# A change to a kernel

A Trainium2 kernel in raw Bass. Each change is traced through the code before it is run; then its result is given, and at the end why.

## The inputs

From the reference program:

~~~python
kernel_name = 'mk_seq_preln_d1_jaxref_r8_678c91'
~~~

The reference program's inputs, by name, type and shape:

~~~text
L0_attn_x: float32 [4, 512, 128]
L0_attn_wq: float32 [128, 128]
L0_attn_w_down: float32 [128, 64]
L0_attn_wk_up: float32 [64, 128]
L0_attn_wv_up: float32 [64, 128]
L0_attn_wo: float32 [128, 128]
L0_ffn_gate_w: float32 [8, 128]
L0_ffn_expert_bias: float32 [8]
L0_ffn_w1: float32 [8, 128, 352]
L0_ffn_w2: float32 [8, 352, 128]
L0_ffn_w3: float32 [8, 128, 352]
~~~

## The kernel

This version passes the check below. Parts that the changes do not touch are left out, as marked.

~~~python
from contextlib import ExitStack
import numpy as np
import concourse.bass as bass
from concourse import mybir
F32 = mybir.dt.float32
BF16 = mybir.dt.bfloat16
U32 = mybir.dt.uint32
I32 = mybir.dt.int32
ALU = mybir.AluOpType
ACT = mybir.ActivationFunctionType
AXX = mybir.AxisListType.X
P = 128
NB, T, E = 4, 512, 128
H = 16
D = E // H
L = E // 2
PAGE = 32
NPAGE = T // PAGE
QT = T // P
NT = NB * QT
EPS = 1e-5
SCALE = 1.0 / float(np.sqrt(D))
PARTS = 3
STEP = 4
MASKS = PARTS * D
SHIFT_ROW = STEP * MASKS
ROWS = SHIFT_ROW + PARTS
BIG = 2.0 ** 126
HG = 4
NHG = H // HG
NU = NB * NHG
RING = 3
VR = 16
AUG = 32
NE, HID = 8, 352
HJ = [(0, 128), (128, 128), (256, 96)]
HP = 3 * P
REGION = NB * T + P
EARLY = (2 * (NB - 1) * T - NE * (P - 1)) // P // 4 * 4
PADS = T + P
NBLK = (2 * NB * T + NE * (P - 1)) // P
LATE = NBLK - EARLY
LATE_ROOM = LATE + -LATE % 4
YRING = 8
ROW = E + 1
NOWHERE = 1 << 20
UNITS = ([(3, a, 1) for a in range(HG)] + [(2, a, 1) for a in range(HG)] + [(1, a, 2) for a in range(0, HG, 2)] + [(0, 0, HG)])
NM = len(UNITS)
def by_dimension(w):
    v = np.asarray(w).reshape(w.shape[0], H, D // 2, 2)
    own = v.transpose(0, 2, 3, 1).reshape(w.shape[0], E)
    swapped = v[..., ::-1].transpose(0, 2, 3, 1).reshape(w.shape[0], E)
    return np.stack([own, swapped], 1)
def weights(wq, w_down, wk_up, wv_up, wo, gate_w):
    return {
        "l_wq": np.ascontiguousarray(by_dimension(wq).reshape(E, 2 * E)),
        "l_wkv": np.ascontiguousarray(np.concatenate(
            [np.asarray(w_down).T, by_dimension(wk_up).reshape(L, 2 * E), np.asarray(wv_up)], 1)),
        "l_wo": np.ascontiguousarray(np.asarray(wo)),
        "l_gate": np.ascontiguousarray(np.asarray(gate_w).T),
    }
def constants():
# ... lines 63 to 76 left out
    return {
        "c_rope": rope.reshape(P, 2 * T),
        "c_krows": np.tile(k_rows, (1, H)).astype(bf),
        "c_ones": np.ones((PARTS, H * T), np.float32).astype(bf),
        "c_qrows": np.tile(q_rows, (1, H)).astype(bf),
        "c_eye": np.eye(P, dtype=np.float32),
        "c_eye16": np.eye(P).astype(bf),
        "c_count": np.stack([np.triu(np.ones((P, P)), 1), np.ones((P, P))], 1).astype(bf),
        "c_expert": np.tile(np.stack([np.arange(NE), REGION * np.arange(NE)]).astype(np.float32), (P, 1, 1)),
        "c_table": np.concatenate([
            np.repeat(np.arange(LATE_ROOM), NE), np.tril(np.ones((NE, NE))).ravel(), REGION * np.arange(NE + 1),
            P * np.arange(LATE_ROOM), np.tile(8.0 ** np.arange(4), LATE_ROOM // 4)]).astype(np.float32)[None],
        "c_dest": ((np.arange(2)[None, None] * P + np.arange(P)[:, None, None]) * NT
                   + np.arange(NT)[None, :, None]).astype(np.int32),
        "c_pad": pad,
    }
def build_block(nc, x, expert_bias, w1, w2, w3, out, l_wq, l_wkv, l_wo, l_gate,
                c_rope, c_krows, c_ones, c_qrows, c_eye, c_eye16, c_count, c_expert, c_table, c_dest, c_pad):
    ds = bass.ds
    with ExitStack() as ctx:
        def sb(name, shape, dt=F32):
            return ctx.enter_context(nc.sbuf_tensor(name, shape, dt))
        def ps(name, shape, dt=F32):
            return ctx.enter_context(nc.psum_tensor(name, shape, dt))
        def sem(name):
            return ctx.enter_context(nc.semaphore(name))
        q_dram = nc.dram_tensor("q_dram", (NB, PARTS, P, T), BF16, kind="Internal").ap()
        k_dram = nc.dram_tensor("k_dram", (NB, PARTS, PARTS, P, T), BF16, kind="Internal").ap()
        rows_dram = nc.dram_tensor("rows_dram", ((NE + 1) * REGION, ROW), F32, kind="Internal").ap()
        y_dram = nc.dram_tensor("y_dram", (2 * NB * T, E), F32, kind="Internal").ap()
        stack = sb("stack", [P, 2, RING, H * T], BF16)
        q_stack, k_stack = stack[:, 0], stack[:, 1]
        x_sb = sb("x_sb", [P, NT, E])
        xn = sb("xn", [P, QT, E])
        split_area = sb("split_area", [P, 4, T])
        v_aug = sb("v_aug", [P, 2, QT * H * VR + VR])
        work = sb("work", [P, 8 * T])
        rope = sb("rope", [P, 2, T])
        parts = sb("parts", [P, 2, 2, PARTS, T], BF16)
# ... lines 116 to 135 left out
        SR = PARTS * HG * QT
# ... lines 137 to 154 left out
        place = sb("place", [P, 2, QT], U32)
        prob = work[:, :].rearrange("p (s g t) -> p s g t", s=2, g=HG)
        q_area = work[:, 0:4 * T].rearrange("p (k t) -> p k t", k=4)
        wkv = work[0:L, 4 * T:4 * T + 4 * E]
        SEQ = H * T // 2
        area = stack[:, :, :, :].rearrange("p w r n -> p (w r n)").bitcast(F32)
        place_of = lambda w, r: area[:, (w * RING + r) * SEQ:(w * RING + r + 1) * SEQ]
        w13 = [place_of(w, 1)[:, 0:NE * HID].rearrange("p (e n) -> p e n", e=NE) for w in range(2)]
        w2_sb = place_of(0, 2)[:, 0:NE * 3 * E].rearrange("p (e j n) -> p e j n", e=NE, j=3)
        y_sb = place_of(0, 0).rearrange("p (k t e) -> p k t e", k=2, e=E)
        assert max(NE * HID, NE * 3 * E, 2 * NT * E) <= SEQ
        block_area, cut = place_of(1, 2), [0]
        def of_block_area(*dims):
            a = cut[0]
            cut[0] += int(np.prod(dims))
            assert cut[0] <= SEQ
            return block_area[:, a:cut[0]].rearrange("p (s n) -> p s n", s=dims[0])
        blk = of_block_area(4, ROW)
        blkT = of_block_area(2, P)
# ... lines 174 to 176 left out
        y_rows = of_block_area(YRING, E)
        where = of_block_area(YRING, 1).bitcast(U32)
# ... lines 179 to 207 left out
        bank_filled, bank_read = sem("bank_filled"), sem("bank_read")
# ... lines 209 to 212 left out
        taken_ready, rows_ready, place_ready = sem("taken_ready"), sem("rows_ready"), sem("place_ready")
        best_found, rows_counted = sem("best_found"), sem("rows_counted")
        rows_sent = sem("rows_sent")
        table_step, table_ready = sem("table_step"), sem("table_ready")
        blk_loaded = [sem(f"blk_loaded{k}") for k in range(4)]
        where_done, blkT_ps, blkT_copied = sem("where_done"), sem("blkT_ps"), sem("blkT_copied")
        up_done, gate_done, hid_done = sem("up_done"), sem("gate_done"), sem("hid_done")
        hidT_ps, hidT_copied, down_done, y_ready = sem("hidT_ps"), sem("hidT_copied"), sem("down_done"), sem("y_ready")
        y_sent = [sem(f"y_sent{k}") for k in range(YRING)]
        y_loaded = [sem(f"y_loaded{b}") for b in range(NB)]
        y_added, out_ready, out_saved = sem("y_added"), sem("out_ready"), sem("out_saved")
        block = ctx.enter_context(nc.Block())
        x_tiles = x.rearrange("b (t p) e -> p (b t) e", p=P)
        out_tiles = out.rearrange("b (t p) e -> p (b t) e", p=P)
        def tiles(b):
            return slice(QT * b, QT * (b + 1))
        def filled(what, n):
            return BANK_USE[what, n] + 1
        def chain_parts(c):
            b = chain_batch(c)
            return parts[:, b % 2, chain_which(c)]
        def save_part(queue, b, w, part):
            if w == 0:
                queue.dma_start(q_dram[b, part], parts[:, b % 2, 0, part, :]).then_inc(parts_saved[b][0], 16)
            else:
                own = parts[:, b % 2, 1, part, :].unsqueeze(1).to_broadcast([P, PARTS, T])
                queue.dma_start(k_dram[b, part].rearrange("k p t -> p k t"), own).then_inc(parts_saved[b][1], 16)
        def load_stack(queue, b, w, cols, loaded):
            for j in range(PARTS):
                src = (q_dram[b], k_dram[b, j])[w].rearrange("k (d h) t -> (k d) (h t)", d=D)
                to = (q_stack, k_stack)[w][j:SHIFT_ROW:STEP, b % RING, cols]
                queue.dma_start(to, src[:, cols]).then_inc(loaded, 16)
        every, first, others = slice(0, H * T), slice(0, HG * T), slice(HG * T, H * T)
        y_tok = y_dram.rearrange("(k p t) e -> p k t e", k=2, t=NT)
        def load_results(queue, b):
            if b < 2:
                for k in range(YRING):
                    queue.wait_ge(y_sent[k], 16 * len(range(k, NBLK, YRING)))
            queue.dma_start(y_sb[:, :, tiles(b), :], y_tok[:, :, tiles(b), :]).then_inc(y_loaded[b], 16)
        @block.sync
        def _(sp):
            sp.dma_start(x_sb[:, tiles(0), :], x_tiles[:, tiles(0), :]).then_inc(x_loaded[0], 16)
            sp.dma_start(wkv, l_wkv).then_inc(wkv_loaded, 16)
            sp.dma_start(x_sb[:, tiles(1), :], x_tiles[:, tiles(1), :]).then_inc(x_loaded[1], 16)
            def mask_rows(r):
                sp.dma_start(q_stack[PARTS:SHIFT_ROW:STEP, r, :], c_qrows).then_inc(rows_loaded[r], 16)
                sp.dma_start(k_stack[PARTS:SHIFT_ROW:STEP, r, :], c_krows).then_inc(rows_loaded[r], 16)
                sp.dma_start(k_stack[SHIFT_ROW:ROWS, r, :], c_ones).then_inc(rows_loaded[r], 16)
            mask_rows(0)
            for part in range(PARTS):
# ... lines 263 to 266 left out
            load_stack(sp, 0, 0, others, stack_loaded[0])
            sp.dma_start(x_sb[:, tiles(2), :], x_tiles[:, tiles(2), :]).then_inc(x_loaded[2], 16)
            mask_rows(1)
            def load_shift(u):
                b, hg = divmod(u, NHG)
                sp.wait_ge(bank_read, filled("shift", u))
                to = q_stack[SHIFT_ROW:ROWS, b % RING, hg * HG * T:(hg + 1) * HG * T]
                sp.dma_start(to.rearrange("k (c q) -> k c q", q=P), shiftT[:, u % 2, :]).then_inc(shift_loaded[u % 2], 16)
            for u in range(NU):
# ... lines 276 to 282 left out
                    if u == LOAD_AFTER[c]:
                        if b >= RING:
                            sp.wait_ge(pv_done, QT * NHG * (b - RING + 1))
                        sp.wait_ge(parts_saved[b][w], 16 * PARTS)
                        load_stack(sp, b, w, every, stack_loaded[b])
                if u == 0:
                    sp.dma_start(x_sb[:, tiles(3), :], x_tiles[:, tiles(3), :]).then_inc(x_loaded[3], 16)
                if u == 1:
                    mask_rows(2)
                    sp.dma_start(rows_dram[NE * REGION:NE * REGION + P, :], c_pad[0:P, :]).then_inc(pad_saved, 16)
                if u == 2:
                    for dst, src in ((wo_sb[:], l_wo), (gwT[:], l_gate),
                                     (bias_sb[:], expert_bias.unsqueeze(0).to_broadcast([P, NE])),
                                     (count[:], c_count), (expert[:], c_expert), (table_in[:], c_table), (dest[:], c_dest)):
                        sp.dma_start(dst, src).then_inc(r_loaded, 16)
            def pad(e):
                sp.wait_ge(rows_counted, 1)
                row = sp.value_load(free_row[0:1, e:e + 1], min_val=e * REGION, max_val=(e + 1) * REGION - PADS)
                sp.dma_start(rows_dram[ds(row, PADS), :], c_pad).then_inc(pad_saved, 16)
            def load_block(n):
                if n in FIRST_OF_TABLE:
                    i = FIRST_OF_TABLE.index(n)
                    sp.wait_ge(table_ready, 2 * i + 1)
                    sp.wait_ge(rows_sent, 16 * 2 * QT * (NB - 1 + i))
                if n >= 4:
                    sp.wait_ge(blkT_ps, n - 3)
                    sp.wait_ge(where_done, n - 3)
                row = sp.value_load(first_rows[0:1, n:n + 1], min_val=0, max_val=NE * REGION)
                sp.dma_start(blk[:, n % 4, :], rows_dram[ds(row, P), :]).then_inc(blk_loaded[n % 4], 16)
            for e in range(NE):
                pad(e)
            for n in range(4):
                load_block(n)
            for what, n in LAST_STEPS:
                if what == "turn blk" and n + 4 < NBLK:
                    load_block(n + 4)
            for b in (0, 2):
                load_results(sp, b)
            for b in range(NB):
                sp.wait_ge(out_ready, b + 1)
                sp.dma_start(out_tiles[:, tiles(b), :], x_sb[:, tiles(b), :]).then_inc(out_saved, 16)
            sp.wait_ge(out_saved, 16 * NB)
        @block.gpsimd
        def _(pool):
            nc.gpsimd.memset(half[:], -0.5).then_inc(half_set, 1)
            def deviation(b):
                pool.wait_ge(half_set, 1)
                pool.wait_ge(var_done, b + 1)
                nc.gpsimd.tensor_tensor(rstd[:, tiles(b)], veps[:, tiles(b)], half[:], ALU.pow).then_inc(rstd_done, 1)
            def normalise(b):
                pool.wait_ge(rstd_done, b + 1)
                if b == 1:
                    pool.wait_ge(xT_ps, 1)
                else:
                    pool.wait_ge(bank_filled, filled("x", b - 1))
                for j in range(QT):
                    t = b * QT + j
                    nc.gpsimd.tensor_scalar(xn[:, j], x_sb[:, t], moments[:, t, 0:1], rstd[:, t:t + 1],
                                            ALU.subtract, ALU.mult).then_inc(xn_ready, 1)
            rotated, rest = split_area[:, 2], split_area[:, 3]
            def add_products(c):
                if c == 0:
                    pool.wait_ge(rope_read, 2)
                else:
                    pool.wait_ge(bank_read, filled("project", 2 * c + 3))
                if c:
                    pool.wait_ge(rest_done, c)
                    pool.wait_ge(part0_done, c)
                nc.gpsimd.tensor_tensor(rotated, split_area[:, 0], split_area[:, 1], ALU.add).then_inc(sum_done, 1)
            def take_part0(c):
                pool.wait_ge(sum_done, c + 1)
                pool.wait_ge(part0_done, c + 1)
                if c:
                    pool.wait_ge(part2_done, c)
                nc.gpsimd.tensor_tensor(rest, rotated, chain_parts(c)[:, 0], ALU.subtract).then_inc(rest_done, 1)
            def take_part1(c):
                pool.wait_ge(rest_done, c + 1)
                pool.wait_ge(part1_done, c + 1)
                nc.gpsimd.tensor_tensor(chain_parts(c)[:, 2], rest, chain_parts(c)[:, 1], ALU.subtract).then_inc(part2_done, 1)
            def split(c):
                add_products(c)
                take_part0(c)
                take_part1(c)
            def second_deviation(b):
                pool.wait_ge(var2, b + 1)
                nc.gpsimd.tensor_tensor(rstd[:, 0:QT], veps[:, 0:QT], half[:], ALU.pow).then_inc(rstd2, 1)
            def second_norm(b):
                pool.wait_ge(rstd2, b + 1)
                if b:
                    pool.wait_ge(bank_filled, filled("turn", b - 1))
                    pool.wait_ge(rows_ready, 2 * QT * b)
                for j in range(QT):
                    nc.gpsimd.tensor_scalar(xn2[:, j], x_sb[:, b * QT + j, :], moments[:, j, 0:1], rstd[:, j:j + 1],
                                            ALU.subtract, ALU.mult).then_inc(xn2_ready, 1)
            def send_rows(m):
                b, j = divmod(m, QT)
                pool.wait_ge(place_ready, b + 1)
                if m == QT * (NB - 1):
                    pool.wait_ge(pad_saved, 16 * (NE + 1))
                for k in range(2):
                    pool.wait_ge(rows_ready, 2 * m + k + 1)
                    nc.gpsimd.indirect_dma_start(
                        out=rows_dram, out_offset=bass.IndirectOffsetOnAxis(ap=place[:, k, j:j + 1], axis=0),
                        in_=rows[:, k, j, :], in_offset=None).then_inc(rows_sent, 16)
            deviation(0)
            deviation(1)
# ... lines 389 to 395 left out
                normalise(b)
                split(2 * b - 1)
                split(2 * b)
            for b in range(NB - 1):
                second_deviation(b)
                if b < NORMS_BY_POOL:
                    second_norm(b)
                for j in range(QT):
                    send_rows(QT * b + j)
            def send_result(n):
                k = n % YRING
                pool.wait_ge(where_done, n + 1)
                pool.wait_ge(y_ready, n + 1)
                nc.gpsimd.indirect_dma_start(
                    out=y_dram, out_offset=bass.IndirectOffsetOnAxis(ap=where[:, k, :], axis=0),
                    in_=y_rows[:, k, :], in_offset=None, bounds_check=2 * NB * T - 1,
                    oob_is_err=False).then_inc(y_sent[k], 16)
            for what, n in LAST_STEPS:
                if what == "out":
                    second_deviation(n)
                elif what == "send":
                    send_rows(n)
                elif what == "down":
                    send_result(n)
        @block.scalar
        def _(act):
            act.dma_start(eye[:], c_eye).then_inc(eye_loaded, 16)
            act.dma_start(w_proj[:, 0:2, :].rearrange("p i e -> p (i e)"), l_wq).then_inc(wq_loaded, 16)
            act.dma_start(rope[:].rearrange("p k t -> p (k t)"), c_rope).then_inc(rope_loaded, 16)
            act.dma_start(eye16[:], c_eye16).then_inc(eye16_loaded, 16)
            def copy_xT(b, bank):
                if b == 0:
                    act.wait_ge(xT_ps, 1)
                else:
                    act.wait_ge(bank_filled, filled("x", b))
                if b >= 2:
                    act.wait_ge(bank_filled, filled("v", b - 2))
                nc.scalar.copy(xT[:, b % 2, :], bank).then_inc(xT_copied if b == 0 else bank_read, 1)
            def round_part0(c):
                b = chain_batch(c)
                act.wait_ge(sum_done, c + 1)
                if b >= 2:
                    act.wait_ge(parts_saved[b - 2][chain_which(c)], 16 * PARTS)
                nc.scalar.copy(chain_parts(c)[:, 0], split_area[:, 2]).then_inc(part0_done, 1)
            def round_part1(c):
                act.wait_ge(rest_done, c + 1)
                nc.scalar.copy(chain_parts(c)[:, 1], split_area[:, 3]).then_inc(part1_done, 1)
            def copy_v(b):
                act.wait_ge(bank_filled, filled("v", b))
                if b >= 2:
                    act.wait_ge(pv_done, QT * NHG * (b - 1))
                to = v_aug[:, b % 2, 0:QT * H * VR].rearrange("p (n r) -> p n r", r=VR)
                nc.scalar.copy(to[:, :, 0:D], ps_m[:, :].rearrange("p (n d) -> p n d", d=D)).then_inc(bank_read, 1)
            def exponential(p):
                v, j = divmod(p, 2)
                n = T - P * (v % QT)
                if j == 0 and v >= 2:
                    act.wait_ge(pv_done, v - 1)
                act.wait_ge(scores_ready, p + 1)
                nc.scalar.activation(prob[:, v % 2, 2 * j:2 * j + 2, 0:n], ps_b2[:, j, :, 0:n], ACT.Exp,
                                     scale=SCALE).then_inc(exp_done, 1)
            def copy_heads(u):
                act.wait_ge(pv_done, QT * (u + 1))
                if u >= 2:
                    act.wait_ge(bank_filled, filled("heads", u - 2))
                nc.scalar.copy(heads_sb[:, u % 2, :], ps_o[:]).then_inc(heads_copied, 1)
            def copy_bank(what, b, to):
                act.wait_ge(bank_filled, filled(what, b))
                nc.scalar.copy(to[:], ps_m[:]).then_inc(bank_read, 1)
            def exp_gate(b):
                act.wait_ge(bank_read, filled("logits", b))
                nc.scalar.activation(route[:, 2], route[:, 1], ACT.Exp).then_inc(gate_exp, 1)
            def scale_rows(b, js):
                act.wait_ge(xn2_ready, QT * (b + 1))
                act.wait_ge(route_step, STEPS_PER_ROUTE * b + STEPS_TO_SCORES)
                if b:
                    act.wait_ge(rows_sent, 16 * 2 * QT * b)
                for j in js:
                    for k in range(2):
                        nc.scalar.activation(rows[:, k, j, 0:E], xn2[:, j], ACT.Copy,
                                             scale=picked[:, 0, k, j:j + 1]).then_inc(rows_ready, 1)
            def load_experts(b):
                act.wait_ge(pv_done, QT * NHG * (b + 1))
                if b == 1:
                    for w, src in enumerate((w1, w3)):
                        act.dma_start(w13[w], src.rearrange("e k n -> k e n")).then_inc(experts_loaded, 16)
                else:
                    for j, (j0, nj) in enumerate(HJ):
                        act.dma_start(w2_sb[0:nj, :, j, :], w2[:, j0:j0 + nj, :].rearrange("e k n -> k e n")).then_inc(experts_loaded, 16)
            def save_keys(part):
                act.wait_ge((part0_done, part1_done, part2_done)[part], 1)
                save_part(act, 0, 1, part)
# ... lines 488 to 496 left out
            def copy_blkT(n):
                act.wait_ge(blkT_ps, n + 1)
                if n >= 2:
                    act.wait_ge(up_done, n - 1)
                nc.scalar.copy(blkT[:, n % 2, :], ps_o[:, 0:P]).then_inc(blkT_copied, 1)
            def silu(n):
                act.wait_ge(up_done, n + 1)
                if n >= 2:
                    act.wait_ge(hid_done, n - 1)
                nc.scalar.activation(gate[:, n % 2, :], ps_b[:, 2 * (n % 2), 0:HID], ACT.Silu).then_inc(gate_done, 1)
            def copy_hidT(n):
                act.wait_ge(hidT_ps, n + 1)
                if n >= 2:
                    act.wait_ge(down_done, n - 1)
                nc.scalar.copy(hidT[:, n % 2, :], ps_a[:, n % 2, 0:HP]).then_inc(hidT_copied, 1)
            for what, n in STEPS + LAST_STEPS:
# ... lines 513 to 521 left out
                    copy_v(n)
                elif what == "scores":
                    exponential(n)
                elif what == "gather":
                    copy_heads(n)
                elif what == "attn":
                    copy_bank("attn", n, attnT)
                elif what == "turn":
                    copy_bank("turn", n, xn2T)
                elif what == "gate exp":
                    exp_gate(n)
                elif what == "scale":
                    scale_rows(n, range(0, 2))
                elif what == "scale others":
                    scale_rows(n, range(2, QT))
                elif what == "experts":
                    load_experts(n)
                elif what == "turn blk":
                    copy_blkT(n)
                elif what == "up":
                    silu(n)
                elif what == "turn hid":
                    copy_hidT(n)
            for b in (1, 3):
                load_results(act, b)
        @block.vector
        def _(dve):
            def norm_stats(b):
                dve.wait_ge(x_loaded[b], 16)
                if b:
                    dve.wait_ge(moments_done, QT * b)
                for j in range(QT):
                    nc.vector.bn_stats(stats[:, j, :], x_sb[:, b * QT + j, :]).then_inc(stats_done, 1)
                for j in range(QT):
                    t = b * QT + j
                    dve.wait_ge(stats_done, t + 1)
                    nc.vector.bn_aggr(moments[:, t, :], stats[:, j, :]).then_inc(moments_done, 1)
                dve.wait_ge(moments_done, QT * (b + 1))
                nc.vector.tensor_scalar(veps[:, tiles(b)], moments[:, tiles(b), 1], EPS, None, ALU.add).then_inc(var_done, 1)
            def norm(b):
                dve.wait_ge(rstd_done, b + 1)
                for j in range(QT):
                    t = b * QT + j
                    nc.vector.tensor_scalar(xn[:, j], x_sb[:, t], moments[:, t, 0:1], rstd[:, t:t + 1],
                                            ALU.subtract, ALU.mult).then_inc(xn_ready, 1)
            def rotate(i, to):
                dve.wait_ge(proj_done, (i + 2) % 4 + 1)
                nc.vector.tensor_tensor(to, ps_b[:, i], rope[:, i % 2], ALU.mult).then_inc(rope_read, 1)
            def split_queries():
                own = parts[:, 0, 0]
                dve.wait_ge(rope_read, 4)
                nc.vector.tensor_tensor(q_area[:, 2], q_area[:, 0], q_area[:, 1], ALU.add).then_inc(q_step, 1)
                dve.wait_ge(q_step, 1)
                nc.vector.tensor_copy(own[:, 0], q_area[:, 2]).then_inc(q_step, 1)
# ... lines 576 to 582 left out
            def rotate_late(n):
                b, i = divmod(n, 4)
                dve.wait_ge(sum_done, 2 * b - 1 + i // 2)
                dve.wait_ge(bank_filled, filled("project", n))
                nc.vector.tensor_tensor(split_area[:, i % 2], ps_m[:], rope[:, i % 2], ALU.mult).then_inc(bank_read, 1)
            def maximum(m):
                u, n = divmod(m, NM)
                qt, a, nh = UNITS[n]
                to = negmax[:, u % 2, :].rearrange("p (a q) -> p a q", a=HG)
                dve.wait_ge(max_scores, m + 1)
                nc.vector.tensor_reduce(to[:, a:a + nh, qt],
                                        ps_a[:, m % 2, 0:nh * P * (qt + 1)].rearrange("p (a k) -> p a k", a=nh),
                                        AXX, ALU.max, negate=True).then_inc(max_read, 1)
            def split_maxima(u):
                own, done = negmax[:, u % 2], 4 * u
                dve.wait_ge(max_read, NM * (u + 1))
                if u:
                    dve.wait_ge(bank_filled, filled("shift", u - 1))
                nc.vector.tensor_copy(shift[:, 0], own).then_inc(shift_step, 1)
                dve.wait_ge(shift_step, done + 1)
# ... lines 603 to 608 left out
            def copy_shiftT(u):
                dve.wait_ge(bank_filled, filled("shift", u))
                if u >= 2:
                    dve.wait_ge(shift_loaded[u % 2], 16 * (u // 2))
                nc.vector.tensor_copy(shiftT[:, u % 2, :], shiftT_ps).then_inc(bank_read, 1)
            def normalise_heads(u):
                b, hg = divmod(u, NHG)
                dve.wait_ge(bank_filled, filled("heads", u))
                if u:
                    dve.wait_ge(bank_read, filled("heads", u - 1))
                nc.vector.reciprocal(inverse_sums[:], heads_ps[:, :, :, D:D + 1]).then_inc(inv_done, 1)
                dve.wait_ge(inv_done, u + 1)
                to = attn[:, :, hg * HG * D:(hg + 1) * HG * D].rearrange("p q (a d) -> p q a d", a=HG)
                nc.vector.tensor_tensor(to, heads_ps[:, :, :, 0:D], inverse_sums[:].to_broadcast([P, QT, HG, D]),
                                        ALU.mult).then_inc(bank_read, 1)
            per = lambda a: a.rearrange("p (t e) -> p t e", e=NE)
            over = lambda a: a.to_broadcast([P, QT, NE])
            R = [per(route[:, k]) for k in range(12)]
# ... lines 627 to 631 left out
            def routed(instruction):
                n_step[0] += 1
                instruction.then_inc(route_step, 1)
                dve.wait_ge(route_step, n_step[0])
            def add_residual(b):
                xb = x_sb[:, tiles(b), :].rearrange("p t e -> p (t e)")
                dve.wait_ge(bank_filled, filled("out", b))
                nc.vector.tensor_tensor(xb, ps_m[:], xb, ALU.add).then_inc(bank_read, 1)
                dve.wait_ge(bank_read, filled("out", b))
                for j in range(QT):
                    nc.vector.bn_stats(stats[:, j, :], x_sb[:, b * QT + j, :]).then_inc(stats2, 1)
                dve.wait_ge(stats2, b * QT + QT)
                for j in range(QT):
                    nc.vector.bn_aggr(moments[:, j, :], stats[:, j, :]).then_inc(moments2, 1)
                dve.wait_ge(moments2, b * QT + QT)
                nc.vector.tensor_scalar(veps[:, 0:QT], moments[:, 0:QT, 1], EPS, None, ALU.add).then_inc(var2, 1)
            def second_norm(b):
                dve.wait_ge(rstd2, b + 1)
                dve.wait_ge(bank_filled, filled("turn", b - 1))
                dve.wait_ge(rows_ready, 2 * QT * b)
                for j in range(QT):
                    nc.vector.tensor_scalar(xn2[:, j], x_sb[:, b * QT + j, :], moments[:, j, 0:1], rstd[:, j:j + 1],
                                            ALU.subtract, ALU.mult).then_inc(xn2_ready, 1)
            def gate_input(b):
                if b == 0:
                    dve.wait_ge(r_loaded, R_LOADS)
                dve.wait_ge(bank_filled, filled("logits", b))
                routed(nc.vector.tensor_reduce(largest, logits, AXX, ALU.max))
                nc.vector.tensor_tensor(R[1], logits, over(largest), ALU.subtract).then_inc(bank_read, 1)
            def choose(b):
                dve.wait_ge(gate_exp, b + 1)
                if b:
                    dve.wait_ge(rows_ready, 2 * QT * b)
                routed(nc.vector.tensor_reduce(total, R[2], AXX, ALU.add))
                routed(nc.vector.reciprocal(inverse, total))
                routed(nc.vector.tensor_tensor(R[3], R[2], over(inverse), ALU.mult))
                routed(nc.vector.tensor_tensor(R[4], R[3], bias_sb[:].unsqueeze(1).to_broadcast([P, QT, NE]), ALU.add))
                for j in range(QT):
                    nc.vector.max(R[5][:, j], R[4][:, j]).then_inc(best_found, 1)
# ... lines 671 to 716 left out
            S = [narrow[:, k] for k in range(8)]
            e1 = lambda k: S[k][:, 0:NE]
            n_table = [0]
            def tabled(instruction):
                n_table[0] += 1
                instruction.then_inc(table_step, 1)
                dve.wait_ge(table_step, n_table[0])
            def begin_at_regions():
                dve.wait_ge(r_loaded, R_LOADS)
                nc.vector.memset(early[:], 0.0).then_inc(early_set, 1)
                nc.vector.tensor_copy(begin[:], region).then_inc(early_set, 1)
                nc.vector.memset(step[:], float(REGION)).then_inc(early_set, 1)
                dve.wait_ge(early_set, 3)
            def make_table(at, room, whole):
# ... lines 731 to 737 left out
                if whole:
                    tabled(nc.vector.tensor_scalar(e1(5), e1(5), float(EARLY), None, ALU.min))
                    nc.vector.tensor_copy(e1(4)[:, 0:1], e1(5)[:, 0:1]).then_inc(early_set, 1)
                    tabled(nc.vector.tensor_tensor(e1(4)[:, 1:NE], e1(5)[:, 1:NE], e1(5)[:, 0:NE - 1], ALU.subtract))
                    dve.wait_ge(early_set, 4 + at // EARLY)
                tabled(nc.vector.tensor_scalar(e1(6), e1(4), -float(P), None, ALU.mult))
                tabled(nc.vector.tensor_tensor(e1(7), e1(6), step[:], ALU.add))
# ... lines 745 to 749 left out
                nc.vector.tensor_scalar(first_rows[:, at:at + room], S[1][:, 0:room], begin[:, 0:1], float(NE * REGION),
                                        ALU.add, ALU.min).then_inc(table_ready, 1)
                tabled(nc.vector.tensor_reduce(S[2][:, 0:room], ended, AXX, ALU.add))
                tabled(nc.vector.tensor_scalar(S[3][:, 0:room], S[2][:, 0:room], float(NE - 1), None, ALU.min))
# ... lines 754 to 756 left out
                if whole:
                    dve.wait_ge(table_ready, 2 * (at // EARLY) + 2)
                    tabled(nc.vector.tensor_tensor(early[:, 0:NE], early[:, 0:NE], e1(4), ALU.add))
                    tabled(nc.vector.tensor_scalar(begin[:], early[:], float(P), None, ALU.mult))
                    tabled(nc.vector.tensor_tensor(begin[:], begin[:], region, ALU.add))
                    tabled(nc.vector.tensor_tensor(step[:], begin[:, 1:NE + 1], begin[:, 0:NE], ALU.subtract))
            def keep_where(n):
                dve.wait_ge(blk_loaded[n % 4], n // 4 * 16 + 16)
                if n >= YRING:
                    dve.wait_ge(y_sent[n % YRING], n // YRING * 16)
                nc.vector.tensor_copy(where[:, n % YRING, :], blk[:, n % 4, E:E + 1].bitcast(U32)).then_inc(where_done, 1)
            def product(n):
                dve.wait_ge(gate_done, n + 1)
                if n >= 2:
                    dve.wait_ge(hidT_ps, n - 1)
                nc.vector.tensor_tensor(hid[:, n % 2, :], ps_b[:, 2 * (n % 2) + 1, 0:HID], gate[:, n % 2, :],
                                        ALU.mult).then_inc(hid_done, 1)
            def result(n):
                dve.wait_ge(down_done, n + 1)
                nc.vector.tensor_copy(y_rows[:, n % YRING, :], ps_a[:, n % 2, HP:HP + E]).then_inc(y_ready, 1)
            for what, n in STEPS + LAST_STEPS:
                if what == "max":
# ... lines 779 to 801 left out
                elif what == "table":
                    if n == 0:
                        begin_at_regions()
                    make_table(*TABLES[n])
                elif what == "up":
                    keep_where(n)
                    product(n)
                elif what == "down":
                    result(n)
            for b in range(NB):
                dve.wait_ge(y_loaded[b], 16)
                nc.vector.tensor_tensor(x_sb[:, tiles(b), :], x_sb[:, tiles(b), :], y_sb[:, 0, tiles(b), :], ALU.add).then_inc(y_added, 1)
                dve.wait_ge(y_added, b + 1)
                nc.vector.tensor_tensor(x_sb[:, tiles(b), :], x_sb[:, tiles(b), :], y_sb[:, 1, tiles(b), :], ALU.add).then_inc(out_ready, 1)
        @block.tensor
        def _(pe):
            def take_bank(what, n):
                if BANK_USE[what, n]:
                    pe.wait_ge(bank_read, BANK_USE[what, n])
            def turn_x(b):
                pe.wait_ge(xn_ready, b * QT + QT)
                bank = ps_m if b else ps_o
                if b:
                    take_bank("x", b)
                for j in range(QT):
                    last = nc.tensor.transpose(bank[:, j * P:(j + 1) * P], xn[:, j, :], eye[:])
                last.then_inc(bank_filled if b else xT_ps, 1)
            def project(i):
                pe.wait_ge(xT_copied, 1)
                if i == 0:
                    pe.wait_ge(wq_loaded, 16)
                if i == 2:
                    pe.wait_ge(bank_read, filled("wkv", 0))
                nc.tensor.matmul(ps_b[:, i], w_proj[:, i], xT[:, 0, :], start=True, stop=True).then_inc(proj_done, 1)
            def project_late(n):
                take_bank("project", n)
                nc.tensor.matmul(ps_m[:], w_proj[:, n % 4], xT[:, n // 4 % 2, :], start=True, stop=True).then_inc(bank_filled, 1)
            def project_v(b):
                take_bank("v", b)
                for j in range(QT):
                    last = nc.tensor.matmul(ps_m[:, j * P:(j + 1) * P], xT[:, b % 2, j * P:(j + 1) * P], w_proj[:, 4], start=True, stop=True)
                last.then_inc(bank_filled, 1)
            def qs(b, h, t0, n, rows):
                return q_stack[0:rows, b % RING, h * T + t0:h * T + t0 + n]
            def ks(b, h, t0, n, rows):
                return k_stack[0:rows, b % RING, h * T + t0:h * T + t0 + n]
# ... lines 848 to 868 left out
            def transpose_shift(u):
                if u == 0:
                    pe.wait_ge(eye16_loaded, 16)
                pe.wait_ge(shift_step, 4 * u + 4)
                take_bank("shift", u)
                nc.tensor.transpose(shiftT_ps, shift[:, :, :].rearrange("p k c -> p (k c)"), eye16[:]).then_inc(bank_filled, 1)
# ... lines 875 to 904 left out
            def turn_heads(u):
                pe.wait_ge(heads_copied, u + 1)
                take_bank("heads", u)
                for j in range(QT):
                    last = nc.tensor.transpose(ps_m[:, j * P:(j + 1) * P], heads_sb[:, u % 2, j * P:(j + 1) * P], eye[:])
                last.then_inc(bank_filled, 1)
            def turn_attn(b):
                take_bank("attn", b)
                for j in range(QT):
                    last = nc.tensor.transpose(ps_m[:, j * P:(j + 1) * P], attn[:, j, :], eye[:])
                last.then_inc(bank_filled, 1)
            def out_project(b):
                if b == 0:
                    pe.wait_ge(r_loaded, R_LOADS)
                take_bank("out", b)
                for j in range(QT):
                    last = nc.tensor.matmul(ps_m[:, j * P:(j + 1) * P], attnT[:, j * P:(j + 1) * P], wo_sb[:], start=True, stop=True)
                last.then_inc(bank_filled, 1)
            def turn_xn2(b):
                pe.wait_ge(xn2_ready, QT * (b + 1))
                take_bank("turn", b)
                for j in range(QT):
                    last = nc.tensor.transpose(ps_m[:, j * P:(j + 1) * P], xn2[:, j, :], eye[:])
                last.then_inc(bank_filled, 1)
            def gate_logits(b):
                take_bank("logits", b)
                for j in range(QT):
                    last = nc.tensor.matmul(ps_m[:, j * NE:(j + 1) * NE], xn2T[:, j * P:(j + 1) * P], gwT[:], start=True, stop=True)
                last.then_inc(bank_filled, 1)
            def ranks(b):
                pe.wait_ge(taken_ready, b + 1)
                take_bank("ranks", b)
                for i in range(QT):
                    here = ps_m[:, i * NE:(i + 1) * NE]
                    nc.tensor.matmul(here, count[:, 0], taken[:, i * NE:(i + 1) * NE], start=True, stop=(i == 0))
                    for j in range(i):
                        nc.tensor.matmul(here, count[:, 1], taken[:, j * NE:(j + 1) * NE], start=False, stop=(j == i - 1))
                for j in range(QT):
                    last = nc.tensor.matmul(ps_m[:, QT * NE:QT * NE + NE], count[:, 1], taken[:, j * NE:(j + 1) * NE],
                                            start=(j == 0), stop=(j == QT - 1))
                last.then_inc(bank_filled, 1)
# ... lines 946 to 952 left out
            def turn_blk(n):
                if n == 0:
                    pe.wait_ge(heads_copied, NU)
                pe.wait_ge(blk_loaded[n % 4], 16 * (n // 4 + 1))
                if n:
                    pe.wait_ge(blkT_copied, n)
                nc.tensor.transpose(ps_o[:, 0:P], blk[:, n % 4, 0:E], eye[:]).then_inc(blkT_ps, 1)
            of = []
            def experts_of(p):
                if 4 * p in FIRST_OF_TABLE:
                    pe.wait_ge(table_ready, 2 * FIRST_OF_TABLE.index(4 * p) + 2)
                packed = pe.value_load(experts[0:1, p:p + 1], min_val=0, max_val=NE ** 4 - 1)
                return [(packed >> 3 * i) & (NE - 1) for i in range(4)]
# ... lines 966 to 978 left out
            def turn_hid(n):
                if n == 0:
                    pe.wait_ge(max_read, NM * NU)
                pe.wait_ge(hid_done, n + 1)
                if n >= 2:
                    pe.wait_ge(y_ready, n - 1)
                for j, (j0, nj) in enumerate(HJ):
                    last = nc.tensor.transpose(ps_a[0:nj, n % 2, j * P:(j + 1) * P], hid[:, n % 2, j0:j0 + nj], eye[:])
                last.then_inc(hidT_ps, 1)
            def down(n):
                pe.wait_ge(hidT_copied, n + 1)
                for j, (j0, nj) in enumerate(HJ):
                    last = nc.tensor.matmul(ps_a[:, n % 2, HP:HP + E], hidT[0:nj, n % 2, j * P:(j + 1) * P], w2_sb[0:nj, ds(of[n], 1), j, :],
                                            start=(j == 0), stop=(j == 2))
                last.then_inc(down_done, 1)
# ... lines 994 to 1028 left out
MAX_PER_STEP = (4, 3, 2, 2)
SHIFT_LATER = 0
NORMS_BY_POOL = 2
assert sum(MAX_PER_STEP) == NM
SAVE_AFTER = {1: 0, 2: 0, 3: 3, 4: 4, 5: 7, 6: 8}
LOAD_AFTER = {1: 1, 2: 1, 3: 5, 4: 6, 5: 9, 6: 10}
TABLES = ((0, EARLY, True), (EARLY, LATE_ROOM, False))
FIRST_OF_TABLE = [at for at, room, whole in TABLES]
# ... lines 1037 to 1057 left out
        def maximum(more):
            nonlocal m
            if more:
                order.append(("max", m))
                m += 1
# ... lines 1063 to 1079 left out
    def blocks(k):
        nonlocal done
        for n in range(done, done + k):
            if n + 1 < NBLK:
                order.append(("turn blk", n + 1))
            order.append(("up", n))
            if n >= 1:
                order.append(("turn hid", n - 1))
            if n >= 2:
                order.append(("down", n - 2))
        done += k
# ... lines 1091 to 1097 left out
STEPS, LAST_STEPS = steps(), last_steps()
BANK_STAGES = ("shift", "heads", "x", "project", "v", "attn", "out", "turn", "logits", "ranks")
BANK_USE = {use: n for n, use in enumerate(
    [("wkv", 0), ("v", 0)] + [(what, n) for what, n in STEPS + LAST_STEPS if what in BANK_STAGES])}
def chain_batch(c):
    return (c + 1) // 2
def chain_which(c):
    return (c + 1) % 2
R_LOADS = 16 * 7
STACK_DMAS = 16 * 2 * PARTS
STEPS_PER_ROUTE, STEPS_TO_SCORES = 18, 12
_PLAIN = ["L0_attn_x", "L0_ffn_expert_bias", "L0_ffn_w1", "L0_ffn_w2", "L0_ffn_w3"]
_LAID_OUT = ["L0_attn_wq", "L0_attn_w_down", "L0_attn_wk_up", "L0_attn_wv_up", "L0_attn_wo", "L0_ffn_gate_w"]
def kernel(**inputs):
# ... lines 1112 to 1115 left out
    for name in _PLAIN:
        a = np.ascontiguousarray(inputs[name])
        arrays[name] = a
        args.append(nc.dram_tensor(name, a.shape, mybir.dt.from_np(a.dtype), kind="ExternalInput").ap())
    laid_out = weights(*[inputs[name] for name in _LAID_OUT])
    out = nc.dram_tensor("out", (NB, T, E), F32, kind="ExternalOutput").ap()
    consts = {}
    for name, a in (laid_out | constants()).items():
        arrays[name] = a
        consts[name] = nc.dram_tensor(name, a.shape, mybir.dt.from_np(a.dtype), kind="ExternalInput").ap()
# ... lines 1126 to 1129 left out
~~~

## The check

Each version is built for the chip and then run in the instruction-level simulator with its race detector on. The run must end, and the outputs must be finite and agree with the reference within bounds. A version can fail by a data race, a semaphore race, a deadlock, NaN or inf, wrong values, a read of memory that it has not written, or a refusal by the build. The simulator fills memory that was never written with NaN and refuses most reads of bytes that still belong to an earlier tile. The race detector takes semaphore waits and drains, with what follows from them, as order. Queue order serves between TensorE's matmuls and transposes, except in the row-tile case below; on another engine it does not order a compute instruction's write after an earlier compute instruction's read, whatever the distance. It also counts as data races, when nothing orders them, two engines on one PSUM bank and 32-partition quadrant, reads included; two matmuls from different row tiles of one tiling mode into one bank and quadrant; and two Pool instructions in which different Q7 cores both read or both write the same 16 partitions, the cores being counted from each operand's start partition. A wait on an engine's compute instruction covers its earlier compute instructions. Most reads of SBUF or PSUM bytes last written under another tensor's name are refused, padding included.

## Change 1, to the kernel above

~~~diff
--- before.py
+++ after.py
@@ -86,12 +86,12 @@
         "c_table": np.concatenate([
             np.repeat(np.arange(LATE_ROOM), NE), np.tril(np.ones((NE, NE))).ravel(), REGION * np.arange(NE + 1),
             P * np.arange(LATE_ROOM), np.tile(8.0 ** np.arange(4), LATE_ROOM // 4)]).astype(np.float32)[None],
-        "c_dest": ((np.arange(2)[None, None] * P + np.arange(P)[:, None, None]) * NT
-                   + np.arange(NT)[None, :, None]).astype(np.int32),
+        "c_dest": (np.arange(P)[:, None, None] + np.arange(NT)[None, :, None] * P + np.zeros((1, 1, 2))).astype(np.int32),
+        "c_zero": np.zeros((P, E), np.float32),
         "c_pad": pad,
     }
 def build_block(nc, x, expert_bias, w1, w2, w3, out, l_wq, l_wkv, l_wo, l_gate,
-                c_rope, c_krows, c_ones, c_qrows, c_eye, c_eye16, c_count, c_expert, c_table, c_dest, c_pad):
+                c_rope, c_krows, c_ones, c_qrows, c_eye, c_eye16, c_count, c_expert, c_table, c_dest, c_zero, c_pad):
     ds = bass.ds
     with ExitStack() as ctx:
         def sb(name, shape, dt=F32):
@@ -103,7 +103,7 @@
         q_dram = nc.dram_tensor("q_dram", (NB, PARTS, P, T), BF16, kind="Internal").ap()
         k_dram = nc.dram_tensor("k_dram", (NB, PARTS, PARTS, P, T), BF16, kind="Internal").ap()
         rows_dram = nc.dram_tensor("rows_dram", ((NE + 1) * REGION, ROW), F32, kind="Internal").ap()
-        y_dram = nc.dram_tensor("y_dram", (2 * NB * T, E), F32, kind="Internal").ap()
+        other_dram = nc.dram_tensor("other_dram", (NB * T, E), F32, kind="Internal").ap()
         stack = sb("stack", [P, 2, RING, H * T], BF16)
         q_stack, k_stack = stack[:, 0], stack[:, 1]
         x_sb = sb("x_sb", [P, NT, E])
@@ -161,7 +161,6 @@
         place_of = lambda w, r: area[:, (w * RING + r) * SEQ:(w * RING + r + 1) * SEQ]
         w13 = [place_of(w, 1)[:, 0:NE * HID].rearrange("p (e n) -> p e n", e=NE) for w in range(2)]
         w2_sb = place_of(0, 2)[:, 0:NE * 3 * E].rearrange("p (e j n) -> p e j n", e=NE, j=3)
-        y_sb = place_of(0, 0).rearrange("p (k t e) -> p k t e", k=2, e=E)
         assert max(NE * HID, NE * 3 * E, 2 * NT * E) <= SEQ
         block_area, cut = place_of(1, 2), [0]
         def of_block_area(*dims):
@@ -219,8 +218,7 @@
         up_done, gate_done, hid_done = sem("up_done"), sem("gate_done"), sem("hid_done")
         hidT_ps, hidT_copied, down_done, y_ready = sem("hidT_ps"), sem("hidT_copied"), sem("down_done"), sem("y_ready")
         y_sent = [sem(f"y_sent{k}") for k in range(YRING)]
-        y_loaded = [sem(f"y_loaded{b}") for b in range(NB)]
-        y_added, out_ready, out_saved = sem("y_added"), sem("out_ready"), sem("out_saved")
+        x_saved, zeros_saved, out_saved = sem("x_saved"), sem("zeros_saved"), sem("out_saved")
         block = ctx.enter_context(nc.Block())
         x_tiles = x.rearrange("b (t p) e -> p (b t) e", p=P)
         out_tiles = out.rearrange("b (t p) e -> p (b t) e", p=P)
@@ -243,12 +241,6 @@
                 to = (q_stack, k_stack)[w][j:SHIFT_ROW:STEP, b % RING, cols]
                 queue.dma_start(to, src[:, cols]).then_inc(loaded, 16)
         every, first, others = slice(0, H * T), slice(0, HG * T), slice(HG * T, H * T)
-        y_tok = y_dram.rearrange("(k p t) e -> p k t e", k=2, t=NT)
-        def load_results(queue, b):
-            if b < 2:
-                for k in range(YRING):
-                    queue.wait_ge(y_sent[k], 16 * len(range(k, NBLK, YRING)))
-            queue.dma_start(y_sb[:, :, tiles(b), :], y_tok[:, :, tiles(b), :]).then_inc(y_loaded[b], 16)
         @block.sync
         def _(sp):
             sp.dma_start(x_sb[:, tiles(0), :], x_tiles[:, tiles(0), :]).then_inc(x_loaded[0], 16)
@@ -289,6 +281,8 @@
                     sp.dma_start(x_sb[:, tiles(3), :], x_tiles[:, tiles(3), :]).then_inc(x_loaded[3], 16)
                 if u == 1:
                     mask_rows(2)
+                    sp.dma_start(other_dram.rearrange("(t p) e -> p t e", p=P),
+                                 c_zero.unsqueeze(1).to_broadcast([P, NT, E])).then_inc(zeros_saved, 16)
                     sp.dma_start(rows_dram[NE * REGION:NE * REGION + P, :], c_pad[0:P, :]).then_inc(pad_saved, 16)
                 if u == 2:
                     for dst, src in ((wo_sb[:], l_wo), (gwT[:], l_gate),
@@ -316,12 +310,6 @@
             for what, n in LAST_STEPS:
                 if what == "turn blk" and n + 4 < NBLK:
                     load_block(n + 4)
-            for b in (0, 2):
-                load_results(sp, b)
-            for b in range(NB):
-                sp.wait_ge(out_ready, b + 1)
-                sp.dma_start(out_tiles[:, tiles(b), :], x_sb[:, tiles(b), :]).then_inc(out_saved, 16)
-            sp.wait_ge(out_saved, 16 * NB)
         @block.gpsimd
         def _(pool):
             nc.gpsimd.memset(half[:], -0.5).then_inc(half_set, 1)
@@ -402,14 +390,20 @@
                     second_norm(b)
                 for j in range(QT):
                     send_rows(QT * b + j)
+            out_rows = out.rearrange("b t e -> (b t) e")
             def send_result(n):
                 k = n % YRING
                 pool.wait_ge(where_done, n + 1)
                 pool.wait_ge(y_ready, n + 1)
+                pool.wait_ge(x_saved, 16 * NB if n >= EARLY else 16 * (NB - 1))
+                if n < 2:
+                    pool.wait_ge(zeros_saved, 16)
+                else:
+                    pool.wait_ge(y_sent[(n - 2) % YRING], 16 * ((n - 2) // YRING + 1))
                 nc.gpsimd.indirect_dma_start(
-                    out=y_dram, out_offset=bass.IndirectOffsetOnAxis(ap=where[:, k, :], axis=0),
-                    in_=y_rows[:, k, :], in_offset=None, bounds_check=2 * NB * T - 1,
-                    oob_is_err=False).then_inc(y_sent[k], 16)
+                    out=(out_rows, other_dram)[n % 2], out_offset=bass.IndirectOffsetOnAxis(ap=where[:, k, :], axis=0),
+                    in_=y_rows[:, k, :], in_offset=None, bounds_check=NB * T - 1,
+                    oob_is_err=False, compute_op=ALU.add).then_inc(y_sent[k], 16)
             for what, n in LAST_STEPS:
                 if what == "out":
                     second_deviation(n)
@@ -417,6 +411,11 @@
                     send_rows(n)
                 elif what == "down":
                     send_result(n)
+            for n in (NBLK - 2, NBLK - 1):
+                pool.wait_ge(y_sent[n % YRING], 16 * (n // YRING + 1))
+            pool.dma_start(out_rows.rearrange("(p t) e -> p (t e)", p=P), other_dram.rearrange("(p t) e -> p (t e)", p=P),
+                           accum_op=ALU.add, max_dma_last_dim=4096).then_inc(out_saved, 16)
+            pool.wait_ge(out_saved, 16)
         @block.scalar
         def _(act):
             act.dma_start(eye[:], c_eye).then_inc(eye_loaded, 16)
@@ -462,6 +461,9 @@
             def copy_bank(what, b, to):
                 act.wait_ge(bank_filled, filled(what, b))
                 nc.scalar.copy(to[:], ps_m[:]).then_inc(bank_read, 1)
+            def save_x(b):
+                act.wait_ge(bank_read, filled("out", b))
+                act.dma_start(out_tiles[:, tiles(b), :], x_sb[:, tiles(b), :]).then_inc(x_saved, 16)
             def exp_gate(b):
                 act.wait_ge(bank_read, filled("logits", b))
                 nc.scalar.activation(route[:, 2], route[:, 1], ACT.Exp).then_inc(gate_exp, 1)
@@ -528,6 +530,7 @@
                     copy_bank("attn", n, attnT)
                 elif what == "turn":
                     copy_bank("turn", n, xn2T)
+                    save_x(n)
                 elif what == "gate exp":
                     exp_gate(n)
                 elif what == "scale":
@@ -542,8 +545,6 @@
                     silu(n)
                 elif what == "turn hid":
                     copy_hidT(n)
-            for b in (1, 3):
-                load_results(act, b)
         @block.vector
         def _(dve):
             def norm_stats(b):
@@ -808,11 +809,6 @@
                     product(n)
                 elif what == "down":
                     result(n)
-            for b in range(NB):
-                dve.wait_ge(y_loaded[b], 16)
-                nc.vector.tensor_tensor(x_sb[:, tiles(b), :], x_sb[:, tiles(b), :], y_sb[:, 0, tiles(b), :], ALU.add).then_inc(y_added, 1)
-                dve.wait_ge(y_added, b + 1)
-                nc.vector.tensor_tensor(x_sb[:, tiles(b), :], x_sb[:, tiles(b), :], y_sb[:, 1, tiles(b), :], ALU.add).then_inc(out_ready, 1)
         @block.tensor
         def _(pe):
             def take_bank(what, n):
~~~

### Trace

1. Hunks in order.
- `c_dest` values change; `c_zero` [128,128] is added and becomes a `build_block` argument.
- `y_dram` becomes `other_dram` (2048,128); the `y_sb` view goes.
- Semaphores `y_loaded`, `y_added`, `out_ready` go; `x_saved`, `zeros_saved` come.
- `y_tok` and `load_results` go.
- SP gains a zeroing DMA at u == 1 and loses its final loads, output stores and final wait.
- Pool: `send_result` accumulates into `out_rows` (even n) or `other_dram` (odd n), with new waits; a final accumulating DMA adds `other_dram` to `out`.
- Activation: `save_x(b)` after `copy_bank("turn", ...)`; its result loads go.
- Vector: the final additions go.

2. Sizes: EARLY = (3072 - 1016)//128 = 16, a multiple of 4. NBLK = 5112//128 = 39. LATE = 23, LATE_ROOM = 24. The last blocks are 37 (odd, `other_dram`) and 38 (even, `out`).

3. Does the new `c_dest` have the same shape and right values? Broadcasting (128,1,1), (1,16,1) and (1,1,2) gives (128,16,2), as before. The value is p + 128*t for both choices. `out_tiles` is "b (t p) e -> p (b t) e", so tile 4b+j, partition p is flat token (4b+j)*128 + p. For t=15, p=127 it is 2047, within `bounds_check=NB * T - 1`. The `.astype(np.int32)` undoes the float from `np.zeros`. This closes.

4. Is `c_zero` legal as a source? `c_zero.unsqueeze(1).to_broadcast([P, NT, E])` is [128,16,128]; the destination "(t p) e -> p t e" is also [128,16,128], naming each element once. The skill page on DMA permits a repeated source. All 2048 rows of `other_dram` are written under that name. The handover of `consts` by name is in left-out `kernel` lines.

5. Can one accumulating DMA name a row twice, which the Trainium skill's DMA page says loses an addend? A block holds one expert's rows, since `of[n]` picks one expert for it. A token's two choices are different experts, so a token stands once in a block. Pad rows should carry NOWHERE = 1<<20, above 2047, dropped by `oob_is_err=False`; the contents of `pad` are left out. Accumulation is issued from Pool, which the same page requires, with fp32 on both sides.

6. Are accumulates into one destination ordered? For n=0 and 1: `zeros_saved` 16. For n=2: `y_sent[0] >= 16`. n=3: `y_sent[1] >= 16`. n=10: `y_sent[0] >= 32`, since 8//8+1 = 2. n=38: slot 36%8 = 4, value 16*(4+1) = 80, and sends 4,12,20,28,36 make exactly 80. Each even send thus follows the previous even one, and likewise odd ones. Only two are in flight, on different tensors.

7. Can different increments meet a `y_sent` wait? The next increment of slot (n-2)%8 comes from send n+6, later in Pool's own program after this wait. On Vector, `keep_where(n)` waits `n // YRING * 16`; the next increment is send n, which waits `where_done` n+1. Closed by those lines.

8. Final DMA: Pool waits for n=37 (slot 5, 16*5) and n=38 (slot 6, 16*5). Slot 5 gets 5,13,21,29,37; slot 6 gets 6,14,22,30,38: both 80. By the chain all earlier sends are complete. Both sides view as [128,2048], contiguous, same row order, 8 KiB per row; 2048 elements is the quoted compute limit of the DMA unit. The meaning of `max_dma_last_dim=4096` is not stated. `out_saved` 16 then ends the run.

9. Who writes `out` before it is read by the accumulates? `save_x(b)` copies `x_sb` after `bank_read >= filled("out", b)`, which is the increment of `add_residual`'s sum into `xb`. No later instruction writes `x_sb`, since the Vector additions are gone. Blocks n < 16 use batches 0 to 2 only (the early table takes only whole blocks of their rows), so they add to rows 0..1535, disjoint from `save_x(3)`'s rows 1536..2047. For this the detector must take actual indices; unordered `send_rows` scatters into `rows_dram` in the base already need that. For n >= 16 the wait is the full 64.

10. The riskier question: `pool.wait_ge(x_saved, ... 16 * (NB - 1))` waits for 48 of a semaphore with four DMAs. If `save_x(3)` could be in flight then, its increments could stand in for those of `save_x(2)`; the DMA page warns of exactly this, and the shared Activation queue gives no completion order. What holds `save_x(3)` back? It stands after `copy_bank("turn", 3)`, which waits for `turn_xn2(3)`, which waits `xn2_ready` 16. Batch 3 is normalised by Vector, since NORMS_BY_POOL = 2, and that waits `rstd2 >= 4`, raised by Pool's `second_deviation(3)`. Pool does this at `("out", 3)` in LAST_STEPS, in its own program order.

11. So if `("down", 0)` precedes `("out", 3)`, Pool has passed the 48 wait before `save_x(3)` can be issued, and the count is exact. `down` 0 is emitted when `blocks` reaches n = 2. Early blocks may only start after `heads_copied` NU, which leaves heads, attn and out of the last batch as stages to fill with blocks. Whether three blocks stand before `out` is in the left-out `last_steps`. If fewer do, this is a semaphore race. The placing of `save_x` after the turn rather than at "out" is what makes the chain pass through Pool. The step stays open on unseen lines.

12. Later 48 waits, n = 1..15, are already implied by n = 0 in program order. The 64 wait is the total.

13. Deadlock? Pool at `send_result(0)` needs `save_x(0..2)`. Those follow `turn` 0..2, which Pool has already served: its loop over NB-1 sends rows of batches 0 to 2 before LAST_STEPS. `send_result(16)` needs `save_x(3)`; block 16 needs the second table, hence batch 3's rows sent, hence its turn. `keep_where(8)` needs send 0, whose waits do not depend on block 8. No cycle shows.

14. Removed waits: `y_sb` lay over stack ring slot 0 and no longer exists, so its waits guard nothing. `y_rows` and `where` slots are still guarded by `y_sent` in `keep_where`; the accumulating DMA reads its source before posting. `rows_dram` is untouched.

15. Weighing: nothing printed fails for certain. The one possible fault is the partial count 48 on `x_saved`, closed by the path through `second_deviation(3)` if a `down` stands before `out` 3. The forecast is a pass, with the semaphore race as the chief alternative.

Verdict before the run: it passes the check (chance of passing: 68 in 100).

### Result

The version failed with a semaphore race.

~~~text
SemaphoreRace: Activation (I-2005) increments semaphore 196:x_saved from 48 to 64 and is not ordered after Pool (I-1162)'s wait for it >= 48, which can be met by Activation (I-1903) (incremented it to 48) and also by this update: on hardware the wait may pass after either.
~~~

## Trying a fix

Steps 10 and 11 found it. Pool (I-1162) waits for 48 on semaphore 196 in `send_result`; I-1903 is likely `save_x(2)`, and I-2005, raising 48 to 64, `save_x(3)`, unordered after that wait. A separate semaphore per batch replaces the partial count and keeps the early sends early.

~~~diff
--- before.py
+++ after.py
@@ -219,5 +219,6 @@
         hidT_ps, hidT_copied, down_done, y_ready = sem("hidT_ps"), sem("hidT_copied"), sem("down_done"), sem("y_ready")
         y_sent = [sem(f"y_sent{k}") for k in range(YRING)]
-        x_saved, zeros_saved, out_saved = sem("x_saved"), sem("zeros_saved"), sem("out_saved")
+        x_saved = [sem(f"x_saved{b}") for b in range(NB)]
+        zeros_saved, out_saved = sem("zeros_saved"), sem("out_saved")
         block = ctx.enter_context(nc.Block())
         x_tiles = x.rearrange("b (t p) e -> p (b t) e", p=P)
@@ -396,5 +397,6 @@
                 pool.wait_ge(where_done, n + 1)
                 pool.wait_ge(y_ready, n + 1)
-                pool.wait_ge(x_saved, 16 * NB if n >= EARLY else 16 * (NB - 1))
+                for b in range(NB if n >= EARLY else NB - 1):
+                    pool.wait_ge(x_saved[b], 16)
                 if n < 2:
                     pool.wait_ge(zeros_saved, 16)
@@ -464,5 +466,5 @@
             def save_x(b):
                 act.wait_ge(bank_read, filled("out", b))
-                act.dma_start(out_tiles[:, tiles(b), :], x_sb[:, tiles(b), :]).then_inc(x_saved, 16)
+                act.dma_start(out_tiles[:, tiles(b), :], x_sb[:, tiles(b), :]).then_inc(x_saved[b], 16)
             def exp_gate(b):
                 act.wait_ge(bank_read, filled("logits", b))
~~~

Each `x_saved[b]` receives one increment of 16, so no other batch can meet its wait. Blocks below `EARLY` still wait for batches 0 to 2, later ones for all four. The base had six semaphores that the change dropped; five now replace them, so the total stays lower. The remaining risk is a hidden fault: the accumulating scatters beside `save_x(3)`, judged by actual rows, or the final DMA with `max_dma_last_dim=4096`. A pass is more likely. Chance of passing: 85 in 100.

The patched version passed the check.

The pass confirms that one semaphore per batch ends the race, and shows no second fault; the patched version was not run on a chip. It cures the fault: sends below `EARLY` still need only batches 0 to 2, so no overlap with `save_x(3)` is given up. The three hunks were run together, so none is proven alone. The waits repeated at sends other than 0 and `EARLY` add no order, and no other printed place needs mending.

## Why change 1 failed

For a wait for at least a count, an increment that it did not count is safe if ordered after the wait, or after the increments that the wait counted; this follows from how the checker treats semaphores. The message finds neither order for the fourth save.

That answers the condition of step 11. Had `("down", 0)` stood before `("out", 3)`, Pool would have waited for the three saves before `second_deviation(3)`. The fourth save would then follow their increments, and the repeated waits of later sends would be safe too. So send 0 likely stands after `("out", 3)`; `last_steps` is left out, and with it the proof.

Before the change each `y_loaded[b]` had one DMA, and `out_saved` was awaited only at its total.

On a chip, by the Trainium skill's DMA page, partial completions of one DMA can fill another's count, so an accumulate could meet a row of `out` not yet saved.

The trace in hindsight. Step 10 named the right semaphore and the right pair, and step 11 the right condition: "If fewer do, this is a semaphore race." Step 12 holds as well: the repeated waits hang on send 0 alone.

What went astray was the weighing. The path through `second_deviation(3)` needs three blocks before the last `out`, and step 15 counted on that with no printed line for it, though the wait was already known to be partial. Step 11's reading of `heads_copied` bounds where the blocks may begin, and does not show that three come before `out` 3.

The patched version still contains the step-6 chains, the final accumulate and the disjoint-row argument of step 9, and it passes the simulator check.

To carry over. When several DMAs raise one semaphore and a wait asks for less than the total, look for a printed order that puts the next increment after the wait or after the increments that it counts; where that order rests on unseen lines, count the wait as a likely semaphore race.
